# A change to a kernel

A Trainium2 kernel in raw Bass. Each change is traced through the code before it is run; then its result is given, and at the end why.

## The inputs

From the reference program:

~~~python
kernel_name = 'mk_decoder_preln_d2_seqx_r8_ee9d0e'
~~~

The reference program's inputs, by name, type and shape:

~~~text
x: float32 [2, 512, 128]
ctx_1024: float32 [2, 154, 128]
mask_BxSxS2_bk1: bool [2, 512, 154]
L0_attn_w_qkv: float32 [384, 128]
L0_attn_w_proj: float32 [128, 128]
L0_attn_q_norm_w: float32 [8]
L0_attn_k_norm_w: float32 [8]
L0_xattn_Wq: float32 [128, 1024]
L0_xattn_Wk: float32 [128, 1024]
L0_xattn_Wv: float32 [128, 1024]
L0_xattn_Wo: float32 [1024, 128]
L0_xattn_bo: float32 [128]
L0_ffn_ln1_w: float32 [128]
L0_ffn_c_attn_w: float32 [128, 384]
L0_ffn_c_proj_w: float32 [128, 128]
L0_ffn_ln2_w: float32 [128]
L0_ffn_router_w: float32 [128, 8]
L0_ffn_w1: float32 [128, 2048]
L0_ffn_w2: float32 [2048, 128]
L1_xattn_Wq: float32 [128, 128]
L1_xattn_bq: float32 [128]
L1_xattn_Wk: float32 [128, 128]
L1_xattn_bk: float32 [128]
L1_xattn_Wv: float32 [128, 128]
L1_xattn_bv: float32 [128]
L1_ffn_rw1: float32 [128, 128]
L1_ffn_rb1: float32 [128]
L1_ffn_rw2: float32 [128, 8]
L1_ffn_rb2: float32 [8]
L1_ffn_we1: float32 [8, 128, 512]
L1_ffn_be1: float32 [8, 512]
L1_ffn_we2: float32 [8, 512, 128]
L1_ffn_be2: float32 [8, 128]
~~~

## The kernel

This version passes the check below. Parts that the changes do not touch are left out, as marked.

~~~python
from contextlib import ExitStack
import concourse.bass as bass
from concourse import mybir
P = 128
NB = 2
NT = 4
TOK = NT * P
CTX = 154
REM = CTX - P
RP = 32
HC = CTX // 2
H = 16
HD = 8
XD = 64
XC = H * XD // P
NP = H // 2
TERM = 6
SLOT = 64
E = 8
# ... lines 20 to 35 left out
C_ID, C_CAUSAL, C_CAUSALT, C_COS, C_SIN, C_TRI, C_END = 0, 128, 640, 768, 800, 832, 896
def decoder(nc, a, out):
    with ExitStack() as ctx:
# ... lines 39 to 41 left out
        def sem(name):
            if name not in sems:
                sems[name] = ctx.enter_context(nc.semaphore(name))
            return sems[name]
        bank = [ctx.enter_context(nc.psum_tensor(f"bank{i}", [P, 512], FP)) for i in range(8)]
        con = sb("con", [P, C_END])
        ident = con[:, C_ID:C_ID + P]
# ... lines 49 to 54 left out
        w_qkv = [sb("w_qkv0", [P, 3 * P]), sb("w_qkv2", [P, 3 * P])]
        w_proj = [sb("w_proj0", [P, P]), sb("w_proj2", [P, P])]
        qk_w = sb("qk_w", [P, 2, HD])
        early = sb("early", [P, 4, H * XD])
# ... lines 59 to 73 left out
        values_x = sb("values_x", [P, 2 * NB * H * XD])
        vx = values_x[:, 0:NB * H * XD].rearrange("p (b n d) -> p b n d", b=NB, n=H)
        vr = values_x[0:2 * RP, NB * H * XD:].rearrange("p (b c n) -> p b c n", b=NB, c=XC)
# ... lines 77 to 82 left out
        zT = sb("zT", [P, NB, TOK])
# ... lines 84 to 90 left out
        qk = sb("qk", [P, 2, NT * H, HD])
        rest = sb("rest", [P, 2, NT * H, HD])
        sq, rope_b = rest, rest
        rms_v = sb("rms_v", [P, 2 * NT * H])
        rms_l = sb("rms_l", [P, 2 * NT * H])
        rms_0 = sb("rms_0", [P, 2 * NT * H])
        rms_t = sb("rms_t", [P, 2 * NT * H])
        rope_c = sb("rope_c", [P, 2, NT, HD])
        rope_s = sb("rope_s", [P, 2, NT, HD])
        slots = sb("slots", [P, 2, NT * H * SLOT], BF)
        qs, ks = (slots[:, i, :].rearrange("p (n c) -> p n c", c=SLOT) for i in range(2))
        v9 = sb("v9", [P, NT, H, 32])
# ... lines 103 to 109 left out
        o_tok = sb("o_tok", [P, NT, P])
        oT = sb("oT", [P, TOK])
# ... lines 112 to 141 left out
        q1T = [oT[:], o_tok[:].rearrange("p t c -> p (t c)")]
        k1T = sb("k1T", [P, NB, CTX])
        v1 = sb("v1", [HC, NB, 2, P])
        def tiles(b):
            return slice(NT * b, NT * b + NT)
        loads = [
# ... lines 148 to 151 left out
            ("att0", w_qkv[0][:], a["w_qkvT"]),
# ... lines 153 to 165 left out
            ("att2", w_qkv[1][:], a["c_attn"]),
            ("att2", w_proj[1][:], a["c_proj"]),
# ... lines 168 to 178 left out
        for g, _, _ in loads:
            group_size[g] = group_size.get(g, 0) + 16
        def loaded(eng, group):
            eng.wait_ge(sem(f"load_{group}"), group_size[group])
        x_stored = sem("x_stored")
        z_ready = sem("z_ready")
        x_added = sem("x_added")
        zT_full = sem("zT_full")
        zT_ready = sem("zT_ready")
        setup = sem("setup")
# ... lines 189 to 194 stand in the diff
        @block.sync
        def _(sp):
            for group, dst, src in loads:
                if group == "moe1":
                    sp.wait_ge(x_added, 4)
                sp.dma_start(dst, src).then_inc(sem(f"load_{group}"), 16)
            out_v = out.rearrange("b (t p) c -> p (b t) c", p=P)
            for b in range(NB):
                sp.wait_ge(x_added, 12 + b + 1)
                sp.dma_start(out_v[:, tiles(b), :], x[:, tiles(b), :]).then_inc(x_stored, 16)
            sp.wait_ge(x_stored, 16 * NB)
        @block.tensor
        def _(pe):
            mm, tr = nc.tensor.matmul, nc.tensor.transpose
            def context(part):
                some = CONTEXT_PARTS[part]
                for i in some:
# ... lines 212 to 217 left out
                    if kind == "keys":
                        loaded(pe, "ctx")
                        loaded(pe, "wk_x")
                        last = mm(o[:, 0:CTX], wk_x[:, c * P:c * P + P], ctxT[:, at:at + CTX],
                                  start=True, stop=True)
                    elif kind == "values":
                        loaded(pe, "wv_x")
                        last = mm(o[:], ctxT[:, at:at + P], wv_x[:, 512 * c:512 * c + 512],
                                  start=True, stop=True)
                    elif kind == "rest":
                        for h in range(2):
                            last = mm(o[RP * h:RP * h + REM, :], ctxT[:, at + P:at + CTX], by_head[:, :, h, :],
                                      start=True, stop=True)
                    elif kind == "keys1":
                        loaded(pe, "l1kv")
                        last = mm(o[:, 0:CTX], wq_l1[:, 1, :], ctxT[:, at:at + CTX], start=True, stop=True)
                    else:
                        last = mm(o[0:HC, 0:P], ctxT[:, at + c * HC:at + c * HC + HC], wq_l1[:, 2, :],
                                  start=True, stop=True)
                    last.then_inc(pre_full, 1)
            def turn_z(s, b):
                pe.wait_ge(z_ready, 2 * s + b + 1)
                for t in range(NT):
                    last = tr(bank[0][:, t * P:t * P + P], z[:, NT * b + t, :], ident)
                last.then_inc(zT_full, 1)
# ... lines 243 to 258 stand in the diff
                    context(1)
                    context(2)
                    pe.wait_ge(pre_done, len(CONTEXT))
                    pe.wait_ge(setup, 1)
                    pe.wait_ge(zeroed, 2)
                def turn_qk(u):
                    g = NP * b + u
# ... lines 266 to 271 left out
                    for j, src in enumerate((qs, ks)):
                        for t in range(NT):
                            at, to = t * H + 2 * u, j * TOK + t * P
                            last = tr(bank[0][:].bitcast(BF)[:, to:to + P],
                                      src[:, at:at + 2, :].rearrange("p h c -> p (h c)"), ident_bf[:])
                    last.then_inc(S("qk_full"), 1)
                def turn_qm(u):
                    g = NP * b + u
                    pe.wait_ge(S("max_ready"), g + 1)
                    pe.wait_ge(S("qk_turned"), NP * b + min(max(u + 2, 3), NP))
                    for t in range(NT):
                        at = t * H + 2 * u
                        last = tr(bank[0][:].bitcast(BF)[:, t * P:t * P + P],
                                  qs[:, at:at + 2, :].rearrange("p h c -> p (h c)"), ident_bf[:])
                    last.then_inc(S("qm_full"), 1)
                def raw_scores(u, some):
                    g = NP * b + u
                    pe.wait_ge(S("qk_turned"), g + 1)
                    for i in some:
                        n_item = 8 * g + i
                        if n_item >= 3:
                            pe.wait_ge(S("max_done"), n_item - 2)
                        hh, t = i % 2, i // 2
                        k0 = (1 + hh) * TOK
                        mm(bank[1 + n_item % 3][:, 0:(t + 1) * P], qkT[:, g % 3, t * P:t * P + P],
                           qkT[:, g % 3, k0:k0 + (t + 1) * P], start=True, stop=True)\
                            .then_inc(S("raw_full"), 1)
                def scores(u, c):
                    g = NP * b + u
# ... lines 301 to 303 left out
                    o = bank[4 + m % 3]
                    for j, at in CHUNKS[c % 3]:
                        k0, w = (1 + c // 3) * TOK + j * P, (NT - j) * P
                        mm(o[:, at:at + w], qkT[:, g % 3, k0:k0 + P], qmT[:, g % 2, j * P:TOK],
                           start=True, stop=False)
                        last = mm(o[:, at:at + P], ident_bf[:], causalT_bf[:], start=False, stop=True)
                    last.then_inc(S("scores_full"), 1)
# ... lines 311 to 318 stand in the diff
                        quarter = 32 * (2 * (u % 2) + hh)
                        last = mm(bank[7][quarter:quarter + 32, j * P:TOK], v9[:, j, 2 * u + hh, :],
                                  pT[:, g % 2, hh, PT_AT[j]:PT_AT[j] + w], start=(j == 0), stop=(j == NT - 1))
                    if j == NT - 1:
                        last.then_inc(S("o_full"), 1)
                def turn_outputs(u):
                    pe.wait_ge(S("quad_ready"), (NP * b + u + 1) // 2)
                    for t in range(NT):
                        last = tr(bank[7][:, t * P:t * P + P], o_quad[:, t * P:t * P + P], ident)
# ... lines 328 to 336 left out
                for u in range(NP):
                    pe.wait_ge(S("qm_turned"), NP * b + u + 1)
                    value_steps = VALUES_AFTER_EVEN if u % 2 else VALUES_AFTER_ODD
                    for c in range(6):
                        scores(u, c)
                        if u + 1 < NP and c < 4:
                            raw_scores(u + 1, (4 + c,))
                        if u + 2 < NP and c >= 3:
                            raw_scores(u + 2, (c - 3,))
                        if u >= 2 and u % 2 and c == 1:
                            turn_outputs(u - 2)
                        if u:
                            for j in value_steps[c]:
# ... lines 350 to 365 stand in the diff
                for t in range(NT):
                    last = mm(bank[7][:, t * P:t * P + P], oT[:, t * P:t * P + P], w_proj[n][:],
                              start=True, stop=True)
                last.then_inc(S("proj_full"), 1)
            def cross_attention(b):
                S = lambda name: sem(f"x_{name}")
                transpose_z(1, b)
                loaded(pe, "wq_x")
                pe.wait_ge(x_added, 2 + b)
                for c in range(XC):
# ... lines 376 to 378 left out
                    mm(bank[c % 2][:], wq_x[:, c * P:c * P + P], zT[:, b, :], start=True, stop=True)\
                        .then_inc(S("q_full"), 1)
                pe.wait_ge(S("q_ready"), XC * (b + 1))
                def scores(i):
                    g = XC * NT * b + i
                    c, t = i // NT, i % NT
                    if g >= 2:
                        pe.wait_ge(S("max_done"), g - 1)
                    for hh in range(2):
                        r = slice(XD * hh, XD * hh + XD)
                        last = mm(bank[2 * (g % 2) + hh][:, 0:CTX], qTx[r, c, t * P:t * P + P],
                                  kTx[r, b, c, :], start=True, stop=True)
                    last.then_inc(S("s_full"), 1)
                def transposes(i):
# ... lines 393 to 400 left out
                    for hh in range(2):
                        at = (2 * (g % 2) + hh) * P
                        last = tr(o[:, at:at + P], xp[:, g % 4, hh, 0:P], ident)
                    if g % 2:
                        last.then_inc(S("pT_full"), 1)
                    last = tr(bank[6][0:2 * RP, t * P:t * P + P], xq[:, g % 4].rearrange("p h k -> p (h k)"), ident)
                    last.then_inc(S("rT_full"), 1)
                def values(c, part):
                    g = XC * b + c
                    if part == 0:
                        pe.wait_ge(S("pT_ready"), 2 * g + 2)
                        if g:
                            pe.wait_ge(S("oT_ready"), g)
                    if part < 2:
                        mm(bank[7][XD * part:XD * part + XD, :], vx[:, b, 2 * c + part, :],
                           xpT[:, g % 2, part, :], start=True, stop=True)
                    else:
                        pe.wait_ge(S("rT_ready"), g + 1)
                        mm(bank[7][:], vr[:, b, c, :], xrT[:, g % 2, :], start=False, stop=True,
                           skip_group_check=True).then_inc(S("o_full"), 1)
# ... lines 421 to 430 left out
                loaded(pe, "wo_x")
                pe.wait_ge(S("oT_ready"), XC * (b + 1))
                for t in range(NT):
                    for c in range(XC):
                        last = mm(bank[7][:, t * P:t * P + P], oxT[:, c, t * P:t * P + P], wo_x[:, c, :],
                                  start=(c == 0), stop=(c == XC - 1))
                last.then_inc(S("proj_full"), 1)
            def experts(s):
                n, fc = (0, F0) if s == 3 else (1, F1)
                S = lambda name: sem(f"m{s}_{name}")
                def router_input(b):
                    if s == 3:
                        return
                    mm(bank[0][:], rw1[:], zT[:, b, :], start=True, stop=True).then_inc(S("r_full"), 1)
                def logits(b):
# ... lines 446 to 449 left out
                    src, w = (zT[:, b, :], router) if s == 3 else (rT, rw2)
                    for t in range(NT):
                        last = mm(bank[1][:, t * E:t * E + E], src[:, t * P:t * P + P], w[:],
                                  start=True, stop=True)
                    last.then_inc(S("logit_full"), 1)
                def hidden(g):
                    b, e = divmod(g, E)
                    for c in range(fc):
# ... lines 458 to 461 left out
                        mm(bank[2 + m % 4][:], w1[n][:, f * P:f * P + P], zT[:, b, :],
                           start=True, stop=True).then_inc(S("h_full"), 1)
                def down(g):
# ... lines 465 to 468 left out
                    for t in range(NT):
                        for c in range(fc):
                            last = mm(bank[6 + g % 2][:, t * P:t * P + P],
# ... lines 472 to 474 left out
                def turn_gates(b):
                    pe.wait_ge(S("gate_ready"), b + 1)
                    for t in range(NT):
                        last = tr(bank[0][0:E, t * P:t * P + P], gate[:, b, t, :], ident)
                    last.then_inc(S("gT_full"), 1)
                def second_bias(b):
# ... lines 481 to 483 left out
                    else:
                        pe.wait_ge(x_added, 2 * s + b)
                    for t in range(NT):
                        last = mm(bank[1][:, t * P:t * P + P], gateT[:, t * P:t * P + P], be2[:],
                                  start=True, stop=True)
                    last.then_inc(S("be2_full"), 1)
                pe.wait_ge(x_added, 2 * s)
                transpose_z(s, 0)
                loaded(pe, "router" if s == 3 else "l1r")
                router_input(0)
                logits(0)
                loaded(pe, "moe0" if s == 3 else "moe1")
                for g in range(NB * E + 1):
                    if g < NB * E:
                        hidden(g)
                    if g == 1:
                        pe.wait_ge(zT_ready, zt_index(s, 1) + 1)
# ... lines 501 to 503 left out
                    if g == 0:
                        turn_z(s, 1)
# ... lines 506 to 511 left out
            def divergence_attention():
                S = lambda name: sem(f"d_{name}")
                pe.wait_ge(x_added, 8)
                own = [(bank[0], bank[1]), (bank[6], bank[7])]
                for b in range(NB):
                    pe.wait_ge(S("p_ready"), NT * (b + 1))
                    for t in range(NT):
                        last = tr(own[b][0][:, t * P:t * P + P], a_p[b][:, t, :], ident)
                    last.then_inc(S("t_full"), 1)
                    pe.wait_ge(S("lp_ready"), NT * (b + 1))
                    for t in range(NT):
                        last = tr(own[b][1][:, t * P:t * P + P], a_lp[b][:, t, :], ident)
                    last.then_inc(S("t_full"), 1)
                for b in range(NB):
                    pe.wait_ge(S("t_ready"), 2 * (b + 1))
                    for t in range(NT):
                        if b:
                            pe.wait_ge(S("e_ready"), NT * (b - 1) + t + 1)
                        mm(bank[2 + t][:], a_pT[b][:, t * P:t * P + P], a_lpT[b], start=True, stop=True)\
                            .then_inc(S("s_full"), 1)
                for b in range(NB):
                    for t in range(NT):
# ... lines 534 to 537 left out
                        for j in range(NT):
                            last = tr(own[b][t % 2][:, j * P:j * P + P], b_p[b][:, t, j * P:j * P + P], ident)
                        last.then_inc(S("eT_full"), 1)
                for b in range(NB):
                    pe.wait_ge(S("eT_ready"), NT * (b + 1))
                    for t in range(NT):
                        for j in range(NT):
                            last = mm(own[b][0][:, t * P:t * P + P], b_pT[b][:, t, j * P:j * P + P],
                                      z[:, NT * b + j, :], start=(j == 0), stop=(j == NT - 1))
                    last.then_inc(S("o_full"), 1)
            def cross_attention_1():
                S = lambda name: sem(f"c_{name}")
                for b in range(NB):
                    transpose_z(5, b)
                    pe.wait_ge(x_added, 8 + b + 1)
                    mm(bank[6 if b else 1][:], wq_l1[:, 0, :], zT[:, b, :], start=True, stop=True)\
                        .then_inc(S("q_full"), 1)
                    pe.wait_ge(S("q_ready"), b + 1)
                    for t in range(NT):
                        last = mm(bank[2 + 2 * b + t // 2][:, t % 2 * CTX:t % 2 * CTX + CTX],
                                  q1T[b][:, t * P:t * P + P], k1T[:, b, :], start=True, stop=True)
                    last.then_inc(S("s_full"), 1)
                for b in range(NB):
                    for i in range(2):
                        pe.wait_ge(S("p_ready"), NT * b + 2 * i + 2)
                        for k in range(NT):
                            t, h = 2 * i + k // 2, k % 2
                            last = tr(bank[2 + 2 * b + i][0:HC, k * P:k * P + P],
                                      b_p[b][:, t, h * HC:h * HC + HC], ident)
                        last.then_inc(S("pT_full"), 1)
                for b in range(NB):
                    pe.wait_ge(S("pT_ready"), 2 * (b + 1))
                    for t in range(NT):
                        for h in range(2):
                            k = 2 * (t % 2) + h
                            last = mm(bank[1 if b else 7][:, t * P:t * P + P],
                                      b_pT[b][0:HC, t // 2, k * P:k * P + P],
                                      v1[:, b, h, :], start=(h == 0), stop=(h == 1))
                    last.then_inc(S("o_full"), 1)
            context(0)
            pe.wait_ge(pre_done, CONTEXT_PARTS[1][0])
            loaded(pe, "con")
            for b in range(NB):
                causal_attention(0, b)
            for b in range(NB):
                cross_attention(b)
            for b in range(NB):
                causal_attention(2, b)
# ... lines 586 to 590 left out
        def _(act):
            af = nc.scalar.activation
            own = sem("act_own")
# ... lines 594 to 601 left out
            def layer_norm():
                norms[0] += 1
                act.wait_ge(log_in, norms[0])
                link(af(ln_log[:], ln_var[:], ACT.Ln))
                af(ln_r0[:], ln_log[:], ACT.Exp, scale=-0.5).then_inc(log_out, 1)
            def copy_zT(s, b):
                act.wait_ge(zT_full, zt_index(s, b) + 1)
                nc.scalar.copy(zT[:, b, :], bank[0][:]).then_inc(zT_ready, 1)
            def context(part):
                for i in CONTEXT_PARTS[part]:
# ... lines 612 to 614 left out
                    if kind == "keys":
                        last = nc.scalar.copy(kTx[:, b, c, :], o[:, 0:CTX])
                    elif kind == "values":
                        last = nc.scalar.copy(vx[:, b, 8 * c:8 * c + 8, :], o[:].rearrange("p (h d) -> p h d", d=XD))
                    elif kind == "rest":
                        for h in range(2):
                            rows_h = slice(RP * h, RP * h + REM)
                            last = nc.scalar.copy(vr[rows_h, b, :, XD * h:XD * h + XD],
                                                  o[rows_h, :].rearrange("p (c d) -> p c d", d=XD))
                    elif kind == "keys1":
                        loaded(act, "cols")
                        last = af(k1T[:, b, :], o[:, 0:CTX], ACT.Identity, bias=bk)
# ... lines 627 to 643 stand in the diff
                    act.wait_ge(S("rms_in"), b + 1)
                    link(af(rms_l[:], rms_v[:], ACT.Ln))
                    af(rms_0[:], rms_l[:], ACT.Exp, scale=-0.5).then_inc(S("rms_out"), 1)
                if s == 0 and b == 0:
                    context(2)
                act.wait_ge(S("qk_ready"), b + 1)
                n = NT * H
                def parts(i, dst, at, times):
                    src = (qk[:, i] if at == 0 else rest[:, i]).unsqueeze(2).to_broadcast([P, n, times, HD])
                    return nc.scalar.copy(dst[:, :, at:at + times * HD].rearrange("p n (r d) -> p n r d", r=times), src)
# ... lines 654 to 658 left out
                def copy_qkT(u, part):
                    g = NP * b + u
                    o = bank[0][:].bitcast(BF)
                    if part == 0:
                        act.wait_ge(S("qk_full"), g + 1)
                        nc.scalar.copy(qkT[:, g % 3, 0:TOK], o[:, 0:TOK])
                        return
                    r = slice(SLOT * (part - 1), SLOT * part)
                    last = nc.scalar.copy(qkT[r, g % 3, part * TOK:part * TOK + TOK], o[r, TOK:2 * TOK])
                    if part == 2:
                        last.then_inc(S("qk_turned"), 1)
                def copy_qmT(u):
                    g = NP * b + u
                    act.wait_ge(S("qm_full"), g + 1)
                    nc.scalar.copy(qmT[:, g % 2, :], bank[0][:].bitcast(BF)[:, 0:TOK]).then_inc(S("qm_turned"), 1)
# ... lines 674 to 677 left out
                for u in range(NP):
                    g = NP * b + u
                    if g >= 2:
                        act.wait_ge(S("o_full"), g - 1)
                    for c in range(6):
                        m = 6 * g + c
                        act.wait_ge(S("scores_full"), m + 1)
                        at, w = TOK * (c % 3), TOK if c % 3 < 2 else TOK // 2
                        af(pT[:, g % 2, c // 3, at:at + w], bank[4 + m % 3][:, 0:w], ACT.Exp)\
# ... lines 687 to 696 stand in the diff
                for c in range(XC):
                    act.wait_ge(S("q_full"), XC * b + c + 1)
                    nc.scalar.copy(qTx[:, c, :], bank[c % 2][:]).then_inc(S("q_ready"), 1)
                n = XC * NT
                def exps(i):
                    g = n * b + i
                    act.wait_ge(S("max_done"), g + 1)
                    if g >= 4:
                        act.wait_ge(S("rT_full"), g - 3)
                    for hh in range(2):
                        last = af(xp[:, g % 4, hh, 0:CTX], xs[:, g % 2, hh, :], ACT.Exp,
                                  bias=xneg[:, g % 2, hh:hh + 1], scale=-1.0,
                                  accum_out=xsum[:, g % 4, hh:hh + 1])
                    last.then_inc(S("p_ready"), 1)
                def copy_pT(k):
                    g = n // 2 * b + k
                    act.wait_ge(S("pT_full"), g + 1)
                    if g >= 4:
                        act.wait_ge(S("o_full"), g // 2 - 1)
                    at = g % 2 * 2 * P
                    nc.scalar.copy(xpT[:, g // 2 % 2, :, at:at + 2 * P].rearrange("p h (t q) -> p t h q", t=2),
                                   bank[4 + g % 2][:].rearrange("p (t h q) -> p t h q", t=2, h=2))\
                        .then_inc(S("pT_ready"), 1)
                for i in range(n + 3):
                    if i < n:
                        exps(i)
                    if i >= 4 and i % 2 == 0:
                        copy_pT((i - 4) // 2)
            def experts(s):
                fc = F0 if s == 3 else F1
                S = lambda name: sem(f"m{s}_{name}")
# ... lines 728 to 734 left out
                copy_zT(s, 0)
                router_input(0)
                exp_logits(0)
                for g in range(NB * E):
# ... lines 739 to 749 left out
                    if g == 0:
                        copy_zT(s, 1)
# ... lines 752 to 755 left out
                    if s == 6 and g % E == BIAS_STEP:
                        act.wait_ge(S("gT_full"), g // E + 1)
                        nc.scalar.copy(gateT[:], bank[0][0:E, :]).then_inc(S("gT_ready"), 1)
                    if s == 3 and g == E + 1:
                        use_log_exp()
                        layer_norm()
                if s == 3:
                    use_log_exp()
                    layer_norm()
            def divergence_attention():
                S = lambda name: sem(f"d_{name}")
# ... lines 767 to 778 left out
                for b in range(NB):
                    act.wait_ge(S("t_full"), 2 * b + 1)
                    nc.scalar.copy(a_pT[b], bank[6 if b else 0][:]).then_inc(S("t_ready"), 1)
                    act.wait_ge(S("t_full"), 2 * b + 2)
                    nc.scalar.copy(a_lpT[b], bank[7 if b else 1][:]).then_inc(S("t_ready"), 1)
# ... lines 784 to 789 left out
                for b in range(NB):
                    for t in range(NT):
                        act.wait_ge(S("eT_full"), NT * b + t + 1)
                        nc.scalar.copy(b_pT[b][:, t, :], bank[6 * b + t % 2][:]).then_inc(S("eT_ready"), 1)
            def cross_attention_1():
                S = lambda name: sem(f"c_{name}")
                def queries(b):
                    copy_zT(5, b)
# ... lines 798 to 800 left out
                layer_norm()
# ... lines 802 to 807 left out
                           bias=c_neg[:, b, t:t + 1], scale=L1X_SCALE, accum_out=b_sum[:, b, t:t + 1])\
                            .then_inc(S("p_ready"), 1)
                for b in range(NB):
                    for i in range(2):
                        act.wait_ge(S("pT_full"), 2 * b + i + 1)
                        nc.scalar.copy(b_pT[b][0:HC, i, :], bank[2 + 2 * b + i][0:HC, :]).then_inc(S("pT_ready"), 1)
            use_log_exp()
# ... lines 815 to 829 stand in the diff
            cross_attention_1()
            layer_norm()
            layer_norm()
            experts(6)
        @block.gpsimd
        def _(pool):
            nc.gpsimd.memset(v9[:, :, :, HD + 1:32], 0.0)
# ... lines 837 to 846 left out
            for g in range(NB * XC * NT):
                pool.wait_ge(sem("x_rs_ready"), g + 1)
# ... lines 849 to 851 left out
                nc.gpsimd.tensor_tensor(p, p, xrs[:, g % 4, :].unsqueeze(2).to_broadcast([P, 2, P]), ALU.mult)\
                    .then_inc(sem("x_p_normed"), 1)
        @block.vector
        def _(dve):
            v = nc.vector
            own = sem("dve_own")
# ... lines 858 to 863 left out
            def inverse_root(r, r0, var, tmp):
                link(v.tensor_tensor(tmp, r0, r0, ALU.mult))
                link(v.tensor_tensor(tmp, tmp, var, ALU.mult))
                link(v.tensor_scalar(tmp, tmp, -0.5, 1.5, ALU.mult, ALU.add))
                link(v.tensor_tensor(r, r0, tmp, ALU.mult))
            def layer_norm(b, src, dst, weight=None, done=None):
                norms[0] += 1
                for t in range(NT):
                    ins = v.bn_stats(ln_stats[:, t, :], src[:, NT * b + t, :])
                link(ins)
                for t in range(NT):
                    ins = v.bn_aggr(ln_mv[:, t, :], ln_stats[:, t, :])
                link(ins)
                v.tensor_scalar(ln_var[:], ln_mv[:, :, 1], EPS_LN, None, ALU.add).then_inc(log_in, 1)
                dve.wait_ge(log_out, norms[0])
                dve.wait_ge(log_in, norms[0])
                inverse_root(ln_r[:], ln_r0[:], ln_var[:], ln_t[:])
                for t in range(NT):
                    ins = v.tensor_scalar(dst[:, NT * b + t, :], src[:, NT * b + t, :], ln_mv[:, t, 0:1],
                                          ln_r[:, t:t + 1], ALU.subtract, ALU.mult)
                if weight is not None:
                    link(ins)
                    d = dst[:, tiles(b), :]
                    ins = v.tensor_tensor(d, d, weight.unsqueeze(1).to_broadcast([P, NT, P]), ALU.mult)
                if done is None:
                    link(ins)
                else:
                    ins.then_inc(done, 1)
            def next_input(s, b):
                if s == 2:
                    loaded(dve, "rows")
                    layer_norm(b, x, y)
                    layer_norm(b, y, z, ln1_w, done=z_ready)
                elif s == 3:
                    layer_norm(b, y, z, ln2_w, done=z_ready)
                else:
                    layer_norm(b, x, z, done=z_ready)
            def make_constants():
                loaded(dve, "con")
                v.tensor_copy(ident_bf[:], ident)
                v.tensor_copy(causalT_bf[:], con[:, C_CAUSALT:C_CAUSALT + P]).then_inc(setup, 1)
                loaded(dve, "qk_w")
                link(v.tensor_scalar(qk_w[:, 0, :], qk_w[:, 0, :], SELF_SCALE, None, ALU.mult))
                half = HD // 2
                for i in range(2):
                    v.tensor_tensor(rope_c[:, i], cos, qk_w[:, i, :].unsqueeze(1).to_broadcast([P, NT, HD]),
                                    ALU.mult)
                    for h in range(2):
                        link(v.tensor_tensor(
# ... lines 913 to 929 stand in the diff
                both = qk[:].rearrange("p i n d -> p (i n) d")
                link(v.memset(qs[:, :, TERM * HD:TERM * HD + 2], 0.0))
                if s == 0:
                    link(v.tensor_tensor(sq[:].rearrange("p i n d -> p (i n) d"), both, both, ALU.mult))
                    link(v.tensor_reduce(rms_v[:], sq[:].rearrange("p i n d -> p (i n) d"), AX, ALU.add))
                    v.tensor_scalar(rms_v[:], rms_v[:], 1.0 / HD, EPS_RMS, ALU.mult, ALU.add)\
# ... lines 936 to 941 left out
                    for i in range(2):
                        for h in range(2):
                            sh = slice(half * h, half * h + half)
                            so = slice(half - half * h, HD - half * h)
                            link(v.tensor_tensor(
                                rope_b[:, i, :, sh].rearrange("p (t h) d -> p t h d", t=NT),
                                qk[:, i, :, so].rearrange("p (t h) d -> p t h d", t=NT),
                                rope_s[:, i, :, sh].unsqueeze(2).to_broadcast([P, NT, H, half]), ALU.mult))
                        q_i = qk[:, i].rearrange("p (t h) d -> p t h d", t=NT)
                        link(v.tensor_tensor(q_i, q_i, rope_c[:, i].unsqueeze(2).to_broadcast([P, NT, H, HD]),
# ... lines 952 to 957 stand in the diff
                    .then_inc(S("rest1"), 1)
                dve.wait_ge(S("rest1"), b + 1)
                dve.wait_ge(S("part2"), b + 1)
                v.tensor_tensor(qs[:, :, 5 * HD:6 * HD], rest[:, 0], qs[:, :, 3 * HD:4 * HD], ALU.subtract)\
                    .then_inc(S("parts_ready"), 1)
                v.tensor_tensor(ks[:, :, 2 * HD:3 * HD], rest[:, 1], ks[:, :, HD:2 * HD], ALU.subtract)
                v.tensor_copy(ks[:, :, 3 * HD:5 * HD], ks[:, :, 0:2 * HD]).then_inc(S("parts_ready"), 1)
                v.tensor_copy(ks[:, :, 5 * HD:6 * HD], ks[:, :, 0:HD]).then_inc(S("parts_ready"), 1)
                def maximum(n_item):
                    g, i = divmod(n_item, 8)
                    u = g % NP
                    dve.wait_ge(S("raw_full"), n_item + 1)
                    if n_item >= 2:
                        dve.wait_ge(S("max_done"), n_item - 1)
                    hh, t = i % 2, i // 2
                    w = (t + 1) * P
                    v.tensor_tensor_reduce(s_scr[:, i % 2, 0:w], bank[1 + n_item % 3][:, 0:w], causal[:, TOK - w:TOK],
                                           1.0, LOWEST, ALU.add, ALU.max, top[:, g % 2, t, hh:hh + 1])\
                        .then_inc(S("max_done"), 1)
                    if i < 7:
                        return
                    dve.wait_ge(S("max_done"), 8 * (g + 1))
# ... lines 980 to 984 left out
                def copy_quad(k):
                    dve.wait_ge(S("o_full"), NP * b + 2 * k + 2)
                    v.tensor_copy(o_quad[:], bank[7][:]).then_inc(S("quad_ready"), 1)
                def outputs(k):
                    dve.wait_ge(S("quad_full"), NP // 2 * b + k + 1)
                    o = bank[7][:].rearrange("p (t h d) -> p t h d", t=NT, h=4)
                    link(v.reciprocal(rsum[:], o[:, :, :, HD]))
                    dst = o_tok[:].rearrange("p t (h d) -> p t h d", h=H)[:, :, 4 * k:4 * k + 4, :]
                    v.tensor_tensor(dst, o[:, :, :, 0:HD], rsum[:].unsqueeze(3).to_broadcast([P, NT, 4, HD]),
                                    ALU.mult).then_inc(S("o_done"), 1)
                first, end = 8 * NP * b, 8 * NP * (b + 1)
# ... lines 996 to 1001 stand in the diff
                        maximum(n_item)
                        if u >= 2 and u % 2 and n_item == first + 13 + 8 * u:
                            outputs(u // 2 - 1)
                    if u == NP - 1:
# ... lines 1006 to 1016 stand in the diff
                if b == 0:
                    loaded(dve, "mask")
                    loaded(dve, "rows")
                    dve.wait_ge(pre_done, len(CONTEXT))
                    for vb in range(NB):
                        for h in range(2):
                            ins = v.tensor_tensor(v1[:, vb, h, :], v1[:, vb, h, :], bv_row[0:HC, :], ALU.add)
                    v.memset(xq, 0.0)
                    link(v.tensor_scalar(mask[:], mask8[:], LOWEST, None, ALU.mult))
                def maxima(i):
# ... lines 1027 to 1031 left out
                    for hh in range(2):
                        ins = v.tensor_tensor_reduce(xs[:, g % 2, hh, :], bank[2 * (g % 2) + hh][:, 0:CTX],
                                                     mask[:, NT * b + t, :], -X_SCALE, -LOWEST, ALU.add,
                                                     ALU.min, xneg[:, g % 2, hh:hh + 1])
                    ins.then_inc(S("max_done"), 1)
# ... lines 1037 to 1040 left out
                def copy_rT(c):
                    g = XC * b + c
                    dve.wait_ge(S("rT_full"), NT * (g + 1))
                    if g >= 2:
                        dve.wait_ge(S("o_full"), g - 1)
                    v.tensor_copy(xrT[:, g % 2, :], bank[6][0:2 * RP, :]).then_inc(S("rT_ready"), 1)
                def copy_oT(c):
                    g = XC * b + c
                    dve.wait_ge(S("o_full"), g + 1)
                    v.tensor_copy(oxT[:, c, :], bank[7][:]).then_inc(S("oT_ready"), 1)
# ... lines 1051 to 1061 left out
                xb = x[:, tiles(b), :]
                loaded(dve, "rows")
                link(v.tensor_tensor(xb, xb, bo.unsqueeze(1).to_broadcast([P, NT, P]), ALU.add))
                dve.wait_ge(S("proj_full"), b + 1)
                v.tensor_tensor(xb, xb, bank[7][:].rearrange("p (t c) -> p t c", t=NT), ALU.add)\
                    .then_inc(x_added, 1)
                dve.wait_ge(x_added, 2 + b + 1)
            def gate_logits(s, b):
                S = lambda name: sem(f"m{s}_{name}")
                dve.wait_ge(S("logit_full"), b + 1)
                src = bank[1][:, 0:NT * E].rearrange("p (t e) -> p t e", t=NT)
                if s == 3:
                    link(v.tensor_copy(logit[:], src))
                else:
                    loaded(dve, "l1r")
                    link(v.tensor_tensor(logit[:], src, rb2[:].unsqueeze(1).to_broadcast([P, NT, E]), ALU.add))
# ... lines 1078 to 1080 left out
            def gates(s, b):
                S = lambda name: sem(f"m{s}_{name}")
                dve.wait_ge(S("gate_in"), b + 1)
                dve.wait_ge(S("gate_out"), b + 1)
                if s == 3:
                    link(v.tensor_reduce(g_sum[:], g_e[:], AX, ALU.add))
# ... lines 1087 to 1097 left out
                link(v.tensor_tensor(g_cmp[:], g_cmp[:], g_eq[:], ALU.add))
                link(v.tensor_reduce(g_rank[:], g_cmp[:], AX, ALU.add))
                ge = g_e[:].rearrange("p t e -> p (t e)")
                link(v.scalar_tensor_tensor(ge, g_rank[:], 1.5, ge, ALU.is_lt, ALU.mult))
                link(v.tensor_reduce(g_sum[:], g_e[:], AX, ALU.add))
# ... lines 1103 to 1106 left out
            def experts(s):
                S = lambda name: sem(f"m{s}_{name}")
# ... lines 1109 to 1112 left out
                for g in range(NB * E):
                    b, e = divmod(g, E)
                    dve.wait_ge(S("e_full"), g + 1)
                    for t in range(NT):
                        dst = total[:, NT * b + t, :]
                        ins = v.scalar_tensor_tensor(dst, bank[6 + g % 2][:, t * P:t * P + P], gate[:, b, t, e:e + 1],
                                                     dst, ALU.mult, ALU.add)
# ... lines 1120 to 1125 left out
                    tb, xb = total[:, tiles(b), :], x[:, tiles(b), :]
                    if s == 6:
                        dve.wait_ge(S("be2_full"), b + 1)
                        link(v.tensor_tensor(tb, tb, bank[1][:].rearrange("p (t c) -> p t c", t=NT), ALU.add))
                    v.tensor_tensor(xb, xb, tb, ALU.add).then_inc(x_added, 1)
                    dve.wait_ge(x_added, 2 * s + b + 1)
                    if s == 3:
                        next_input(4, b)
            def divergence_attention():
                S = lambda name: sem(f"d_{name}")
                for b in range(NB):
                    dve.wait_ge(z_ready, 8 + b + 1)
                    v.tensor_reduce(a_max[:, b, :], z[:, tiles(b), :], AX, ALU.max, negate=True)\
                        .then_inc(S("max_ready"), 1)
                for b in range(NB):
# ... lines 1141 to 1145 left out
                    for t in range(NT):
                        v.tensor_scalar(a_lp[b][:, t, :], z[:, NT * b + t, :], a_nb[:, b, t:t + 1], None, ALU.add)\
                            .then_inc(S("lp_ready"), 1)
                for b in range(NB):
                    dve.wait_ge(S("lp_ready"), NT * (b + 1))
                    dve.wait_ge(S("p_ready"), NT * (b + 1))
                    for t in range(NT):
                        ins = v.tensor_tensor_reduce(a_scr[b][:, t, :], a_p[b][:, t, :], a_lp[b][:, t, :], 1.0, 0.0,
                                                     ALU.mult, ALU.add, a_ent[:, b, t:t + 1])
# ... lines 1155 to 1160 left out
                for b in range(NB):
                    add_normed(4, b, S("o_full"), bank[6 if b else 0])
            def add_normed(s, b, full, o):
                dve.wait_ge(full, b + 1)
                for t in range(NT):
                    xt = x[:, NT * b + t, :]
                    ins = v.scalar_tensor_tensor(xt, o[:, t * P:t * P + P], b_rs[:, b, t:t + 1], xt,
                                                 ALU.mult, ALU.add)
                ins.then_inc(x_added, 1)
                dve.wait_ge(x_added, 2 * s + b + 1)
                next_input(s + 1, b)
            def cross_attention_1():
                S = lambda name: sem(f"c_{name}")
# ... lines 1174 to 1181 left out
                for b in range(NB):
                    dve.wait_ge(S("p_ready"), NT * (b + 1))
                    link(v.reciprocal(b_rs[:, b, :], b_sum[:, b, :]))
                for b in range(NB):
                    add_normed(5, b, S("o_full"), bank[1 if b else 7])
            loaded(dve, "x")
            for b in range(NB):
# ... lines 1189 to 1201 stand in the diff
            experts(6)
CONTEXT = ([("keys", b, c) for b in range(NB) for c in range(XC)]
           + [(kind, b, c) for b in range(NB) for kind, c in (("values", 0), ("values", 1), ("rest", 0))]
           + [(kind, b, c) for b in range(NB) for kind, c in (("keys1", 0), ("values1", 0), ("values1", 1))])
# ... lines 1206 to 1211 stand in the diff
def kernel(**inputs):
    import numpy as np
    import concourse.bacc as bacc
    from concourse.bass_utils import run_bass_kernel_spmd
    def arr(name):
        return np.asarray(inputs[name])
    con = np.zeros((P, C_END), np.float32)
# ... lines 1219 to 1257 left out
~~~

## The check

Each version is built for the chip and then run in the instruction-level simulator with its race detector on. The run must end, and the outputs must be finite and agree with the reference within bounds. A version can fail by a data race, a semaphore race, a deadlock, NaN or inf, wrong values, a read of memory that it has not written, or a refusal by the build. The simulator fills memory that was never written with NaN and refuses most reads of bytes that still belong to an earlier tile.

## Change 1, to the kernel above

~~~diff
--- before.py
+++ after.py
@@ -189,6 +189,7 @@
         log_in, log_out = sem("log_in"), sem("log_out")
         zeroed = sem("zeroed")
         pre_full, pre_done = sem("pre_full"), sem("pre_done")
+        qkv_bank = [bank[i] for i in (1, 2, 3, 0)]
         def context_bank(i):
             return bank[(0, 5, 6, 7)[i % 4]]
         block = ctx.enter_context(nc.Block())
@@ -243,16 +244,24 @@
             def transpose_z(s, b):
                 turn_z(s, b)
                 pe.wait_ge(zT_ready, zt_index(s, b) + 1)
+            def project_qkv(s, b):
+                n = 0 if s == 0 else 1
+                S = lambda name: sem(f"a{s}_{name}")
+                pe.wait_ge(zT_ready, zt_index(s, b) + 1)
+                loaded(pe, "att0" if s == 0 else "att2")
+                if b == 1:
+                    pe.wait_ge(S("max_done"), 8 * NP)
+                for t in range(NT):
+                    mm(qkv_bank[t][:, 0:3 * P], zT[:, b, t * P:t * P + P], w_qkv[n][:],
+                       start=True, stop=True).then_inc(S("qkv_full"), 1)
             def causal_attention(s, b):
                 n = 0 if s == 0 else 1
                 S = lambda name: sem(f"a{s}_{name}")
-                transpose_z(s, b)
-                loaded(pe, "att0" if s == 0 else "att2")
-                if s == 2 or b == 1:
-                    pe.wait_ge(x_added, 2 * s + b)
-                for t in range(NT):
-                    mm(bank[1 + t][:, 0:3 * P], zT[:, b, t * P:t * P + P], w_qkv[n][:],
-                       start=True, stop=True).then_inc(S("qkv_full"), 1)
+                if b == 0:
+                    if s == 2:
+                        pe.wait_ge(x_added, 2 * s)
+                    turn_z(s, 0)
+                    project_qkv(s, 0)
                 pe.wait_ge(S("v_ready"), b + 1)
                 pe.wait_ge(S("qk_copied"), 2 * (b + 1))
                 if s == 0 and b == 0:
@@ -311,8 +320,10 @@
                 def values(u, j):
                     g = NP * b + u
                     if j == 0:
-                        if u % 2 == 0 and g:
+                        if u % 2 == 0 and u:
                             pe.wait_ge(S("o_done"), g // 2)
+                        if u == 0 and b:
+                            pe.wait_ge(x_added, 2 * s + b)
                         pe.wait_ge(S("pT_ready"), 6 * (g + 1))
                     w = (NT - j) * P
                     for hh in range(2):
@@ -350,16 +361,20 @@
                                 values(u - 1, j)
                         if c == 4 and u + 1 < NP:
                             turn_qm(u + 1)
+                        if c == 1 and u == NP - 1 and b == 0:
+                            turn_z(s, 1)
                     if u + 2 < NP:
                         raw_scores(u + 2, (3,))
                     if u + 3 < NP:
                         turn_qk(u + 3)
+                if b == 0:
+                    project_qkv(s, 1)
                 for j in range(NT):
                     values(NP - 1, j)
                 turn_outputs(NP - 1)
                 pe.wait_ge(S("o_done"), NP // 2 * (b + 1))
                 for t in range(NT):
-                    last = tr(bank[0][:, t * P:t * P + P], o_tok[:, t, :], ident)
+                    last = tr(bank[4][:, t * P:t * P + P], o_tok[:, t, :], ident)
                 last.then_inc(S("oT_full"), 1)
                 loaded(pe, "proj0" if s == 0 else "att2")
                 pe.wait_ge(S("oT_ready"), b + 1)
@@ -627,17 +642,23 @@
                     else:
                         last = nc.scalar.copy(v1[:, b, c, :], o[0:HC, 0:P])
                     last.then_inc(pre_done, 1)
-            def causal_attention(s, b):
+            def copy_qkv(s, b):
                 S = lambda name: sem(f"a{s}_{name}")
-                copy_zT(s, b)
                 act.wait_ge(zeroed, 2)
                 for t in range(2):
                     act.wait_ge(S("qkv_full"), NT * b + t + 1)
                     rows_t = slice(t * H, t * H + H)
-                    src = bank[1 + t][:, 0:3 * P].rearrange("p (j h d) -> p j h d", j=3, h=H)
+                    src = qkv_bank[t][:, 0:3 * P].rearrange("p (j h d) -> p j h d", j=3, h=H)
                     af(qk[:, 0, rows_t, :], src[:, 0], ACT.Copy, scale=1.0 if s == 0 else SELF_SCALE)
                     nc.scalar.copy(qk[:, 1, rows_t, :], src[:, 1])
+                    if b and t == 0:
+                        act.wait_ge(S("o_full"), NP)
                     nc.scalar.copy(v9[:, t, :, 0:HD], src[:, 2]).then_inc(S("qk_copied"), 1)
+            def causal_attention(s, b):
+                S = lambda name: sem(f"a{s}_{name}")
+                if b == 0:
+                    copy_zT(s, 0)
+                    copy_qkv(s, 0)
                 if s == 0 and b == 0:
                     context(1)
                 if s == 0:
@@ -687,10 +708,16 @@
                             .then_inc(S("pT_ready"), 1)
                         if u and u + 2 < NP and c < 3:
                             copy_qkT(u + 2, c)
+                        if b == 1 and u == NORM_UNIT and c == 0:
+                            layer_norm()
                         if u + 1 < NP and c == 4:
                             copy_qmT(u + 1)
+                        if b == 0 and u == NP - 1 and c == 2:
+                            copy_zT(s, 1)
+                if b == 0:
+                    copy_qkv(s, 1)
                 act.wait_ge(S("oT_full"), b + 1)
-                nc.scalar.copy(oT[:, :], bank[0][:]).then_inc(S("oT_ready"), 1)
+                nc.scalar.copy(oT[:, :], bank[4][:]).then_inc(S("oT_ready"), 1)
             def cross_attention(b):
                 S = lambda name: sem(f"x_{name}")
                 copy_zT(1, b)
@@ -815,15 +842,16 @@
             layer_norm()
             context(0)
             layer_norm()
-            def batches(s, stage):
-                for b in range(NB):
-                    stage(b)
-                    layer_norm()
-                    if s == 1:
-                        layer_norm()
-            batches(0, lambda b: causal_attention(0, b))
-            batches(1, cross_attention)
-            batches(2, lambda b: causal_attention(2, b))
+            for b in range(NB):
+                causal_attention(0, b)
+            layer_norm()
+            for b in range(NB):
+                cross_attention(b)
+                layer_norm()
+                layer_norm()
+            for b in range(NB):
+                causal_attention(2, b)
+            layer_norm()
             experts(3)
             divergence_attention()
             layer_norm()
@@ -913,17 +941,29 @@
                             rope_s[:, i, :, half * h:half * h + half], sin[:, :, half * h:half * h + half],
                             qk_w[:, i, half - half * h:HD - half * h].unsqueeze(1).to_broadcast([P, NT, half]),
                             ALU.mult))
-            def causal_attention(s, b):
+            def copy_qkv(s, b):
                 S = lambda name: sem(f"a{s}_{name}")
                 for t in range(2, NT):
                     dve.wait_ge(S("qkv_full"), NT * b + t + 1)
                     rows_t = slice(t * H, t * H + H)
-                    src = bank[1 + t][:, 0:3 * P].rearrange("p (j h d) -> p j h d", j=3, h=H)
+                    src = qkv_bank[t][:, 0:3 * P].rearrange("p (j h d) -> p j h d", j=3, h=H)
                     v.tensor_scalar(qk[:, 0, rows_t, :], src[:, 0], 1.0 if s == 0 else SELF_SCALE, None,
                                     ALU.mult)
                     v.tensor_copy(qk[:, 1, rows_t, :], src[:, 1])
+                    if b and t == 2:
+                        dve.wait_ge(S("o_full"), NP)
                     ins = v.tensor_copy(v9[:, t, :, 0:HD], src[:, 2])
                 ins.then_inc(S("v_ready"), 1)
+            def add_projected(s, b):
+                dve.wait_ge(sem(f"a{s}_proj_full"), b + 1)
+                dst = x if s == 0 else y
+                v.tensor_tensor(dst[:, tiles(b), :], dst[:, tiles(b), :],
+                                bank[7][:].rearrange("p (t c) -> p t c", t=NT), ALU.add).then_inc(x_added, 1)
+                dve.wait_ge(x_added, 2 * s + b + 1)
+            def causal_attention(s, b):
+                S = lambda name: sem(f"a{s}_{name}")
+                if b == 0:
+                    copy_qkv(s, 0)
                 dve.wait_ge(S("v_ready"), b + 1)
                 dve.wait_ge(S("qk_copied"), 2 * (b + 1))
                 n = NT * H
@@ -952,6 +992,8 @@
                                              ALU.mult))
                     link(v.tensor_tensor(both, both, rope_b[:].rearrange("p i n d -> p (i n) d"), ALU.add))
                 dve.sem_inc(S("qk_ready"), 1)
+                if b == 1:
+                    add_projected(s, 0)
                 dve.wait_ge(S("part1"), b + 1)
                 v.tensor_tensor(rest[:, 0], qk[:, 0], qs[:, :, 0:HD], ALU.subtract)
                 v.tensor_tensor(rest[:, 1], qk[:, 1], ks[:, :, 0:HD], ALU.subtract)\
@@ -996,6 +1038,8 @@
                 for n_item in range(first, first + 12):
                     maximum(n_item)
                 for u in range(NP):
+                    if b == 1 and u == NORM_UNIT:
+                        next_input(s + 1, 0)
                     if u >= 2 and u % 2:
                         copy_quad(u // 2 - 1)
                     for n_item in range(first + 12 + 8 * u, min(first + 20 + 8 * u, end)):
@@ -1006,11 +1050,11 @@
                         outputs(u // 2 - 1)
                 copy_quad(NP // 2 - 1)
                 outputs(NP // 2 - 1)
-                dve.wait_ge(S("proj_full"), b + 1)
-                dst = x if s == 0 else y
-                v.tensor_tensor(dst[:, tiles(b), :], dst[:, tiles(b), :],
-                                bank[7][:].rearrange("p (t c) -> p t c", t=NT), ALU.add).then_inc(x_added, 1)
-                dve.wait_ge(x_added, 2 * s + b + 1)
+                if b == 0:
+                    copy_qkv(s, 1)
+                else:
+                    add_projected(s, 1)
+                    next_input(s + 1, 1)
             def cross_attention(b):
                 S = lambda name: sem(f"x_{name}")
                 n = XC * NT
@@ -1189,13 +1233,13 @@
                 next_input(0, b)
             make_constants()
             dve.wait_ge(zeroed, 2)
-            def batches(s, stage):
-                for b in range(NB):
-                    stage(b)
-                    next_input(s + 1, b)
-            batches(0, lambda b: causal_attention(0, b))
-            batches(1, cross_attention)
-            batches(2, lambda b: causal_attention(2, b))
+            for b in range(NB):
+                causal_attention(0, b)
+            for b in range(NB):
+                cross_attention(b)
+                next_input(2, b)
+            for b in range(NB):
+                causal_attention(2, b)
             experts(3)
             divergence_attention()
             cross_attention_1()
@@ -1206,6 +1250,7 @@
 CONTEXT_PARTS = (range(0, 8), range(8, 16), range(16, len(CONTEXT)))
 VALUES_AFTER_EVEN = ((), (), (), (0,), (1,), (2, 3))
 VALUES_AFTER_ODD = ((), (), (0,), (1,), (2,), (3,))
+NORM_UNIT = 2
 BIAS_STEP = 4
 def zt_index(s, b):
     return 2 * s + b - (2 if s > 4 else 0)
~~~

### Trace

**Step 1, the hunks in order.**
- `qkv_bank` = banks 1, 2, 3, 0; tile t=3 was in bank 4.
- PE: new `project_qkv`. Batch 0 does `turn_z` plus `project_qkv` at the head of `causal_attention`.
- PE `values`: `o_done` only for `u` nonzero; `x_added` at u=0, b=1.
- PE: `turn_z(s, 1)` at u=7, c=1 of batch 0. `project_qkv(s, 1)` comes after the loop. The o_tok transposes go to bank 4.
- ACT: `copy_qkv` split out, with a wait `o_full >= NP` before the v9 write. `layer_norm` at b=1, u=2, c=0; `copy_zT(s, 1)` at u=7, c=2; oT is copied from bank 4.
- ACT driver: one `layer_norm` after each causal pair.
- DVE: `copy_qkv` and `add_projected` split out. `add_projected(s, 0)` follows `qk_ready` of batch 1, and `next_input(s+1, 0)` sits at u=2 of batch 1. The tail and driver are rewritten.
- `NORM_UNIT = 2`.

**Step 2, bank 0 as a QKV bank, first trip (s=0, b=0).** Does it meet the context matmuls, whose banks are `(0, 5, 6, 7)[i % 4]`? Before the attention PE waits `pre_done` >= 8, so items 0 to 7 have been copied out. `turn_z(0, 0)` fills bank 0, and `project_qkv` waits `zT_ready` 1, so ACT has read it. Matmul t=3 then writes bank 0. The next bank 0 writer is context item 8. PE first waits `v_ready` 1, attached to DVE's last v9 copy, which follows its bank 0 reads in DVE's strict FIFO. `qk_copied` 2 covers ACT on banks 1 and 2. Those two waits separate the uses.

**Step 3, bank 0 and banks 1 to 3 for batch 1's QKV.** At u=7 the loop head waits `qm_turned` 8, so ACT has read the last qm transpose. That copy follows every `copy_qkT` on ACT. No raw or turn work uses bank 0 after that, so `turn_z(s, 1)` is clear to write it. `project_qkv(s, 1)` waits `zT_ready`, freeing bank 0, and `max_done` 64, the last of items 0 to 63, freeing banks 1 to 3. Can `max_done` 64 be reached? Item 63's raw score is issued at the end of u=5 or during u=6, and DVE's items 60 to 63 fall in its u=6 trip. Before them, `outputs(1)` at item 53 needs the `turn_outputs(3)` that PE issues at u=5, c=1. Nothing there depends on the projection.

**Step 4, z and zT.** `z_ready` for (s, 1) is 2s+2. For s=0 both initial norms give 2; for s=2 `next_input(2, 1)` gives 6 before DVE enters that attention. `zT_full` order stays (s,0), (s,1), matching `zt_index`. `copy_zT(s, 1)` overwrites `zT[:, 1]`, whose earlier reader at s=2 is the cross query matmul, finished before `x_added` 4. ACT meets it after exp(7,2), whose scores follow `turn_z` in PE's queue, so neither blocks the other.

**Step 5, qk, qs and v9 overwritten early.** Does batch 1's V land while values(7) of batch 0 still reads v9? `project_qkv(s, 1)` precedes `values(NP - 1, j)` on PE. ACT copies q and k for t=0, then waits `o_full` 8; DVE has the same wait at t=2, and `copy_quad(3)` already needed 8. `o_full` rises once per unit and values(7) needs only `pT_ready` 48, which ACT's finished loop supplies. The early q/k writes go into `qk`, whose batch 0 readers finished before `qs` and `ks` could be transposed. DVE's batch 1 memset of `qs` follows `o_full` 8, hence every PE transpose of qs.

**Step 6, bank 4 for the outputs.** Its readers are score exps with m%3=0. values(7,0) waits `pT_ready` 48, so all have ended. ACT copies bank 4 to oT and PE waits `oT_ready` before projecting, so scores(0,0) of batch 1 (m=48, bank 4) comes later. The waits on lines 301 to 303 are left out, but bank 4's last reader is already covered.

**Step 7, bank 7.** Batch 0's projection is written after `o_done` 4. PE now goes on without an immediate `x_added` wait. The first later writer is values(0,0) of batch 1, which waits `x_added` 2s+1: 1 at s=0, 5 at s=2. `add_projected(s, 0)` makes exactly that count. Dropping the `o_done` wait at g=8 is covered by PE's own earlier `o_done` 4. At b=0, s=2 the `x_added` 4 wait covers cross attention; at s=0 the full `pre_done` wait covers context.
Deadlock? DVE's `proj_full` 1 needs `oT_ready` 1. ACT gives that after `copy_qkv(s, 1)`, whose needs are `qkv_full` and `o_full`. Both precede the projection on PE. No cycle. `o_tok` is rewritten by outputs in batch 1 only after `proj_full` 1.

**Step 8, removed waits.** `x_added` 2s+1 before batch 1's QKV is gone; it protected bank 7, covered in step 7, and the QKV banks, covered in step 3. After projection, PE in batch 1 waits `v_ready` 2 and `qk_copied` 4, so `turn_qk` on bank 0 and raw item 64 (bank 1+64%3 = 2) follow the copies.

**Step 9, pairing of norms.** DVE, s=0: one at u=2, one at the end. ACT: one in the loop, one after. Cross: two per batch on both. s=2: again one and one, then experts. Counts match.
The placement at u=2: DVE has finished items first+12 to first+27. Raw item 27 is issued by PE at the end of u=1, after `copy_qkT(3)`, which ACT does within u=1. DVE then raises `log_in` and waits `log_out`. ACT reaches its norm after exp(2,0) and `copy_qkT(4, 0)`. scores(2,0) needs `qm_turned` for unit 2, hence max items to 23, done. `turn_qk(4)` is issued at the end of u=1; its waits are left out. Raw items 24 to 27 need `max_done` within the batch of at most 25. DVE stands at 28, so PE gets through and the norm completes.

**Step 10, data of the early norm.** `next_input(s+1, 0)` reads x or y tiles 0 to 3 after `add_projected` waited for `x_added`. It writes z tiles 0 to 3, last read by `turn_z(s, 0)`. `turn_z(s, 1)` reads tiles 4 to 7, rewritten only at the end. `next_input(3, 0)` reads y, which s=2 updates. `x_added` still rises in order 1, 2, 3, 4, 5, 6, so SP's and the experts' thresholds hold.

**Step 11, next stage.** `transpose_z(1, 0)` writes bank 0, free through `qm_turned` 16; cross queries then wait `x_added` 2. The experts wait `x_added` 6 first. New operands are ordinary PSUM reads by ACT and DVE and fp32 matmuls of 384 columns within a bank.

**Step 12, weighing.** No fault followed from the printed lines. The riskiest new access is batch 1's V written to v9 with values(7) still queued, closed by `wait_ge(S("o_full"), NP)` on both engines. Next is the bank 0 reuse, closed by `zT_ready` and `v_ready`. What remains is the left-out waits of `turn_qk` and possible aliases. The forecast is a pass.

Verdict before the run: it passes the check (chance of passing: 87 in 100).

### Result

The version passed the check.

## Why change 1 passed

A near version deadlocked:

~~~text
DeadlockException: Deadlock detected!
simulate(): machine quiescent with 24 timeline(s) still parked — deadlock:
  core 0 I-1026: parked on SemWait { wait: SyncWait { sync_type: semaphore, id: 137, ant_name: Some("a0_max_done"), wait_mode: sem_ge_imm, wait_value: Some(93), wait_reg: None }, receive_overhead_ns: 29 }
  core 0 I-4515: parked on SemWait { wait: SyncWait { sync_type: semaphore, id: 141, ant_name: Some("a0_scores_full"), wait_mode: sem_ge_imm, wait_value: Some(65), wait_reg: None }, receive_overhead_ns: 8 }
[cut]
~~~

From that version to this one:

~~~diff
--- before.py
+++ after.py
@@ -709,10 +709,10 @@
                         if u and u + 2 < NP and c < 3:
                             copy_qkT(u + 2, c)
+                        if b == 1 and u == NORM_UNIT and c == 0:
+                            layer_norm()
                         if u + 1 < NP and c == 4:
                             copy_qmT(u + 1)
                         if b == 0 and u == NP - 1 and c == 2:
                             copy_zT(s, 1)
-                    if b == 1 and u == NORM_UNIT:
-                        layer_norm()
                 if b == 0:
                     copy_qkv(s, 1)
~~~

The easiest place to break it is the norm moved into batch 1. DVE runs `next_input(s + 1, 0)` at `u == NORM_UNIT` and stops for `log_out`, with maxima done only through item 64+27 = 91. ACT must therefore reach its `layer_norm()` using only what PE can issue before the maximum of item 92 is done.

The line that ensures this is `if b == 1 and u == NORM_UNIT and c == 0:`. ACT needs `scores_full` 61 (m = 60), and PE's last raw item before that, 91, waits for `max_done` 89, while DVE reaches 92.

The near version put the norm after all six exps of unit 2. Its message shows two of the three waits of the cycle. `a0_scores_full` >= 65 is m = 64, so g = 10, u = 2, c = 4: ACT is still in front of its norm. `a0_max_done` >= 93 is `n_item - 2` for item 95, `raw_scores(3, (7,))`, which PE issues at u = 2, c = 3, before `scores(2, 4)`. That needs maximum 92, the first that DVE runs after the norm. DVE's own park falls in the cut part, so its wait for `log_out` is likely, read from the code.

The deciding rule comes from the code: each engine's stream is in program order, so a rendezvous must not depend on work queued behind it.

The trace in hindsight. Step 9 decided it: "DVE stands at 28" against raw items needing "at most 25" recounts to 92 maxima done against a need of 89, and ACT's norm needs only `scores(2, 0)`. It did not test how late the ACT call could stand; after c = 4 would fail, as the near run shows. Step 3's "end of u=5 or during u=6" narrows to u = 6, c = 3 for item 63; `max_done` 64 stays reachable. Steps 6 and 9 touched left-out waits in `scores` and `turn_qk`. The pass settles those doubts and the possible aliases for the simulator only; the chip was not run.

To carry over. When a step that two engines do together is moved inside a pipelined loop, compute the last item each engine can reach before it, and check that no third engine's work ahead of it waits on items queued behind it.
